# A change to a kernel

A Trainium2 kernel in Tile for eight cores. Each change is traced through the code before it is run; then its result is given, and at the end why.

## The inputs

From the reference program:

~~~python
kernel_name = 'mk_sandwich_d1_jaxref_r4_ffcc90'
~~~

The reference program's inputs, by name, type and shape, before any split over the cores:

~~~text
L0_attn_x: bfloat16 [4, 512, 512]
L0_attn_wq: bfloat16 [2048, 512]
L0_attn_wk: bfloat16 [512, 512]
L0_attn_wv: bfloat16 [512, 512]
L0_attn_wo: bfloat16 [512, 2048]
L0_attn_q_norm_w: bfloat16 [2048]
L0_attn_k_norm_w: bfloat16 [512]
L0_ffn_gate_w: bfloat16 [1408, 512]
L0_ffn_up_w: bfloat16 [1408, 512]
L0_ffn_down_w: bfloat16 [512, 1408]
L0_ffn_gate_s: bfloat16 [1408]
L0_ffn_up_s: bfloat16 [1408]
L0_ffn_down_s: bfloat16 [512]
~~~

## The kernel

This version passes the check below.

~~~python
import numpy as np
import concourse.bass as bass
import concourse.tile as tile
from concourse import mybir
from concourse.masks import make_identity
BF = mybir.dt.bfloat16
F32 = mybir.dt.float32
ALU = mybir.AluOpType
ACT = mybir.ActivationFunctionType
ENG = mybir.EngineType
AX = mybir.AxisListType
GROUPS = [list(range(8))]
JS = ("core_a", "core_b")
ALL = ("core_a", "core_b", "hbm")
NH = 32
ND = 4
NV = NH - ND
def decay_tables():
    s = np.arange(128)[:, None, None]
    off = np.array([0, 128, 256])[None, :, None]
    slope = (2.0 ** (-0.25 * np.arange(ND, NH)))[None, None, :]
    return np.exp(slope * (s - off - 64.0)).astype(np.float32)
def input_shard_spec():
    return {
        "L0_attn_x": (JS, None, None),
        "L0_attn_wq": (JS, "hbm"),
        "L0_attn_wk": (JS, "hbm"),
        "L0_attn_wv": (JS, "hbm"),
        "L0_attn_wo": ("hbm", JS),
        "L0_ffn_gate_w": (ALL, None),
        "L0_ffn_up_w": (ALL, None),
        "L0_ffn_gate_s": (ALL,),
        "L0_ffn_up_s": (ALL,),
        "L0_ffn_down_w": (ALL, None),
        "L0_ffn_down_s": (ALL,),
    }
def kernel(tc, ins, outs):
    with (
        tc.sbuf_pool(name="const", bufs=1) as cp,
        tc.sbuf_pool(name="work", bufs=4) as wp,
        tc.psum_pool(name="ps", bufs=4) as pp,
        tc.manual_schedule(),
    ):
        body(tc, ins, outs, cp, wp, pp)
def body(tc, ins, outs, cp, wp, pp):
    nc = tc.nc
    out = outs[0]
    X = ins["L0_attn_x"]
    par = nc.sync.partition_id() % 2
    def bank(dtype=F32, cols=512, tag="s"):
        return pp.tile([128, cols], dtype, name="ps" + tag, tag=tag, bufs=4 if tag == "s" else 2)
    ident = cp.tile([128, 128], BF, name="ident")
    make_identity(nc, ident[:])
    ones = cp.tile([128, 128], BF, name="ones")
    nc.vector.memset(ones[:], 1.0)
    junk_in = cp.tile([128, 512], BF, name="junk_in", tag="junk")
    nc.vector.memset(junk_in[:], 0.0)
    mhalf = cp.tile([128, 4], F32, name="mhalf")
    nc.vector.memset(mhalf[:], -0.5)
    blk = cp.tile([128, 2], BF, name="blk")
    nc.vector.memset(blk[:], 0.0)
    for h in range(2):
        nc.vector.memset(blk[64 * h:64 * h + 64, h:h + 1], 1.0)
    wk_n = cp.tile([128, 256], BF, name="wk_n")
    nc.scalar.dma_start(out=wk_n[:], in_=ins["L0_attn_wk"][:, :])
    xs = cp.tile([128, 4, 512], BF, name="xs")
    nc.sync.dma_start(
        out=xs[:, 0:2, :],
        in_=X[0, bass.ds((1 - par) * 128, 256), :].rearrange("(t p) d -> p t d", p=128))
    nc.sync.dma_start(out=xs[:, 2, :], in_=X[0, bass.ds((3 - par) * 128, 128), :])
    nc.sync.dma_start(out=xs[:, 3, :], in_=X[0, bass.ds(par * 128, 128), :])
    wq_n = cp.tile([128, 4, 256], BF, name="wq_n")
    wq_v = ins["L0_attn_wq"].rearrange("(h r d) m -> h d r m", h=2, r=4)
    for h in range(2):
        nc.scalar.dma_start(out=wq_n[64 * h:64 * h + 64], in_=wq_v[h])
    wv_n = cp.tile([128, 256], BF, name="wv_n")
    nc.scalar.dma_start(out=wv_n[:], in_=ins["L0_attn_wv"][:, :])
    ftab = nc.inline_tensor(decay_tables(), name="decays")
    fac = cp.tile([128, 3, NV], F32, name="fac")
    nc.sync.dma_start(out=fac[:], in_=ftab[:, :, :])
    warm = cp.tile([128, 1], F32, name="warm")
    nc.scalar.activation(warm[:], mhalf[:, 0:1], ACT.Exp)
    qn = cp.tile([32, 2, 64], BF, name="qn")
    kn = cp.tile([8, 2, 64], BF, name="kn")
    nc.sync.dma_start(
        out=qn[:], in_=ins["L0_attn_q_norm_w"].rearrange("(h o d) -> h o d", o=1, d=64)
        .to_broadcast([32, 2, 64]))
    nc.sync.dma_start(
        out=kn[:], in_=ins["L0_attn_k_norm_w"].rearrange("(h o d) -> h o d", o=1, d=64)
        .to_broadcast([8, 2, 64]))
    table = nc.inline_tensor(
        np.stack([np.zeros((128, 1)), np.ones((128, 1))]).astype(np.float32), name="parity")
    flag = cp.tile([128, 1], F32, name="flag")
    wo_n = cp.tile([128, 2, 512], BF, name="wo_n")
    gun = [cp.tile([88, 2, 512], BF, name=f"{nm}n") for nm in ("gate", "up")]
    sbc = [cp.tile([128, 176], BF, name=f"{nm}c") for nm in ("gate", "up")]
    dn = cp.tile([64, 1408], BF, name="dn", tag="dn")
    dc = cp.tile([128, 64], BF, name="dc")
    def late_loads(after):
        first = nc.sync.dma_start(
            out=wo_n[:], in_=ins["L0_attn_wo"].rearrange("(t p) c -> p t c", p=128))
        tc.add_manual_dep(
            first.ins, after.ins.name,
            mybir.DependencyInfo(mybir.DependencyClass.Sync, mybir.DependencyReason.DATA),
            reason="loads behind the gather")
        for i, nm in enumerate(("gate", "up")):
            nc.sync.dma_start(
                out=gun[i][:], in_=ins[f"L0_ffn_{nm}_w"].rearrange("(t p) d -> p t d", t=2))
            nc.sync.dma_start(
                out=sbc[i][:],
                in_=ins[f"L0_ffn_{nm}_s"].rearrange("(o p) -> o p", o=1).to_broadcast([128, 176]))
        nc.sync.dma_start(out=dn[:], in_=ins["L0_ffn_down_w"][:, :])
        nc.sync.dma_start(
            out=dc[:], in_=ins["L0_ffn_down_s"].rearrange("(o p) -> o p", o=1).to_broadcast([128, 64]))
        nc.sync.dma_start(
            out=flag[:], in_=table[bass.ds(par, 1), :, :].rearrange("a p o -> (a p) o"))
    sk = cp.tile([128, 256], BF, name="sk")
    sq = cp.tile([128, 1024], BF, name="sq")
    sv = cp.tile([128, 256], BF, name="sv")
    so = cp.tile([128, 1024], BF, name="so")
    sgu = cp.tile([128, 8, 176], BF, name="sgu")
    sd = cp.tile([128, 704], BF, name="sd")
    gk = cp.tile([128, 8, 256], BF, name="gk", tag="gk")
    gq = cp.tile([128, 8, 1024], BF, name="gq", tag="gq")
    gv = cp.tile([128, 8, 256], BF, name="gv", tag="gv")
    go = cp.tile([128, 8, 1024], BF, name="go")
    ggu = cp.tile([128, 8, 8, 176], BF, name="ggu")
    gd = cp.tile([128, 8, 704], BF, name="gd")
    st1 = cp.tile([128, 4, 6], F32, name="st1")
    mv1 = cp.tile([128, 4, 2], F32, name="mv1")
    sm1 = cp.tile([128, 1], F32, name="sm1")
    nm1 = cp.tile([128, 4], F32, name="nm1")
    hT = cp.tile([128, 4, 512], BF, name="hT")
    rs1 = cp.tile([128, 4], F32, name="rs1")
    ev1 = cp.tile([128, 4], F32, name="ev1")
    kraw = cp.tile([128, 4, 512], BF, name="kraw", tag="D")
    kT = cp.tile([128, 4, 512], BF, name="kT")
    ksq = cp.tile([128, 4, 512], BF, name="ksq", tag="C")
    rk = cp.tile([128, 4], F32, name="rk")
    V = [cp.tile([128, 8, 65], BF, name=f"V{i}") for i in range(5)]
    for i in range(4):
        nc.gpsimd.memset(V[i][:, :, 64:65], 1.0)
    dist = cp.tile([128, 3, 128], F32, name="dist")
    nc.gpsimd.iota(dist[:], [[128, 3], [1, 128]], base=0, channel_multiplier=-1,
                   allow_small_or_imprecise_dtypes=True)
    nc.gpsimd.affine_select(out=dist[:], in_=dist[:], pattern=[[128, 3], [1, 128]], base=0,
                            channel_multiplier=-1, compare_op=ALU.is_ge, fill=1.0e6)
    nc.gpsimd.affine_select(out=dist[:], in_=dist[:], pattern=[[-128, 3], [-1, 128]], base=256,
                            channel_multiplier=1, compare_op=ALU.is_ge, fill=1.0e6)
    dec = cp.tile([128, 3, ND, 128], BF, name="dec")
    frep = cp.tile([128, 3, NV, 65], BF, name="frep", tag="frep")
    wcol = cp.tile([128, 4, 4], F32, name="wcol")
    knt = cp.tile([128, 8], F32, name="knt")
    pieces = [(gk, sk), (gq, sq), (gv, sv), (go, so), (ggu, sgu), (gd, sd)]
    with tc.collective(
        replica_groups=GROUPS, shared_outs=[g[:] for g, _ in pieces], sems=len(pieces)
    ) as cc:
        def gather(n):
            g, src = pieces[n]
            cc.remote_dma_broadcast_einops(
                g[:], src[:], remote_sem=cc.sems[n],
                repeat="R p k f -> S p k R f" if g is ggu else "R p f -> S p R f")
            cc.wait_inc(cc.sems[n], 16, acquire=[g[:]])
        def transposes(blocks, tag="s"):
            pt = bank(BF, 1024, tag=tag)
            for o, src in blocks:
                p, n = src.shape[0], src.shape[1]
                nc.tensor.transpose(pt[0:n, o:o + p], src, ident[0:p, 0:p])
            return pt
        def spread_factors(u, q):
            sl = slice(7 * q, 7 * q + 7)
            nc.gpsimd.tensor_copy(frep[:, u, sl], fac[:, u, sl].unsqueeze(2).to_broadcast([128, 7, 65]))
        pt = transposes([(128 * k, wk_n[:, 128 * k:128 * k + 128]) for k in range(2)])
        nc.vector.tensor_copy(sk[:], pt[:, 0:256])
        gather(0)
        for k in range(2):
            pt = transposes([(128 * r, wq_n[:, r, 128 * k:128 * k + 128]) for r in range(4)])
            if k == 0:
                nc.vector.tensor_copy(sq[:, 0:512], pt[:, 0:512])
            else:
                late_loads(nc.scalar.copy(sq[:, 512:1024], pt[:, 0:512]))
        gather(1)
        svp = transposes([(128 * k, wv_n[:, 128 * k:128 * k + 128]) for k in range(2)], tag="f")
        for q in range(4):
            spread_factors(2, q)
        hn = [wp.tile([128, 512], BF, name="hn", bufs=4) for _ in range(4)]
        def bn(i):
            nc.vector.bn_stats(st1[:, i, :], xs[:, i, :])
        def ag(i):
            nc.vector.bn_aggr(mv1[:, i, :], st1[:, i, :])
        def neg(i):
            nc.vector.tensor_scalar(nm1[:, i:i + 1], mv1[:, i, 0:1], -1.0, None, op0=ALU.mult)
        def centre(i):
            nc.scalar.activation(hn[i][:], xs[:, i, :], ACT.Identity, bias=nm1[:, i:i + 1])
        def flip(i):
            pt = transposes([(128 * k, hn[i][:, 128 * k:128 * k + 128]) for k in range(4)])
            nc.vector.tensor_copy(hT[:, :, 128 * i:128 * i + 128],
                                  pt[:, 0:512].rearrange("p (k t) -> p k t", k=4))
        junk = bank(tag="O")
        def heat(n):
            for _ in range(n):
                nc.tensor.matmul(junk[:], lhsT=ones[:], rhs=junk_in[:], start=True, stop=True)
        heat(5)
        bn(0)
        bn(1)
        ag(0)
        neg(0)
        bn(2)
        ag(1)
        neg(1)
        ag(2)
        nc.scalar.activation(hn[3][:], xs[:, 3, :], ACT.Copy, accum_out=sm1[:])
        centre(0)
        nc.vector.tensor_scalar(hn[2][:], xs[:, 2, :], mv1[:, 2, 0:1], None, op0=ALU.subtract)
        nc.vector.tensor_scalar(nm1[:, 3:4], sm1[:], 1.0 / 512, None, op0=ALU.mult)
        nc.vector.tensor_scalar(hn[3][:], xs[:, 3, :], nm1[:, 3:4], None, op0=ALU.subtract)
        centre(1)
        flip(0)
        heat(1)
        flip(2)
        flip(3)
        flip(1)
        nc.scalar.copy(sv[:], svp[:, 0:256])
        gather(2)
        bn(3)
        ag(3)
        nc.vector.tensor_scalar(rs1[:], mv1[:, :, 1], 1e-5, None, op0=ALU.add)
        nc.vector.tensor_scalar(ev1[:], rs1[:], 1e-6, None, op0=ALU.mult)
        for q in range(4):
            spread_factors(1, q)
        nc.gpsimd.tensor_tensor(rs1[:], rs1[:], mhalf[:], op=ALU.pow)
        for j in range(4):
            ps = bank()
            for kt in range(4):
                nc.tensor.matmul(
                    ps[:], lhsT=gk[:, 2 * j + kt // 2, 128 * (kt % 2):128 * (kt % 2) + 128],
                    rhs=hT[:, kt, :], start=kt == 0, stop=kt == 3)
            nc.scalar.activation(ksq[:, j, :], ps[:], ACT.Square)
            nc.vector.tensor_copy(kraw[:, j, :], ps[:])
        def rsqrt(dst, scale, eps):
            nc.vector.scalar_tensor_tensor(dst, dst, scale, eps, op0=ALU.mult, op1=ALU.add)
            nc.gpsimd.tensor_tensor(dst, dst, mhalf[:, 0:dst.shape[1]], op=ALU.pow)
        def k_sums():
            hk = bank(tag="O")
            for t in range(4):
                for j in range(4):
                    c = (t * 4 + j) * 2
                    nc.tensor.matmul(hk[:, c:c + 2], lhsT=ksq[:, j, 128 * t:128 * t + 128],
                                     rhs=blk[:], start=True, stop=True)
            nc.vector.reduce_sum(rk[:], hk[:, 0:32].rearrange("p (t c) -> p t c", t=4), axis=AX.X)
            rsqrt(rk[:], 1.0 / 512, ev1[:])
        pt = bank(BF, 1024, tag="O")
        nc.tensor.transpose(pt[:, 0:32], qn[:].rearrange("h i d -> h (i d)"), ident[0:32, 0:32])
        nc.tensor.transpose(pt[:, 32:40], kn[:].rearrange("h i d -> h (i d)"), ident[0:8, 0:8])
        nc.vector.tensor_scalar(knt[:], pt[:, 32:40], 0.125, None, op0=ALU.mult)
        for h in range(2):
            sl = slice(64 * h, 64 * h + 64)
            qv = pt[sl, 0:32].rearrange("p (j h r) -> p j h r", j=4, h=2)[:, :, h, :]
            kv = knt[sl].rearrange("p (j h) -> p j h", h=2)[:, :, h:h + 1].to_broadcast([64, 4, 4])
            nc.vector.tensor_tensor(wcol[sl], qv, kv, op=ALU.mult)
        qT = [[None] * 4 for _ in range(2)]
        qsq, qw, rqs, hss = [None] * 2, [None] * 2, [None] * 2, [None] * 2
        for qt in range(2):
            qsq[qt] = [cp.tile([128, 512], BF, name=f"qsq{qt}{j}", tag=f"qsq{j}") for j in range(4)]
            qw[qt] = [cp.tile([128, 512], BF, name=f"qw{qt}{j}", tag=f"qw{j}") for j in range(4)]
        qps = {}
        def q_mm(qt, j, r0, r1):
            if r0 == 0:
                qps[qt, j] = bank(tag="f")
            ps = qps[qt, j]
            for r in range(r0, r1):
                for kt in range(4):
                    o = ((kt % 2) * 4 + r) * 128
                    nc.tensor.matmul(
                        ps[:, 128 * r:128 * r + 128], lhsT=gq[:, 2 * j + kt // 2, o:o + 128],
                        rhs=hT[:, kt, 256 + 128 * qt:384 + 128 * qt], start=kt == 0, stop=kt == 3)
        def q_evac(qt, j):
            ps = qps[qt, j]
            nc.scalar.activation(qsq[qt][j][:], ps[:], ACT.Square)
            nc.vector.tensor_tensor(
                qw[qt][j][:].rearrange("p (r t) -> p r t", r=4), ps[:].rearrange("p (r t) -> p r t", r=4),
                wcol[:, j, :].unsqueeze(2).to_broadcast([128, 4, 128]), op=ALU.mult)
        def q_sums(qt, tag):
            hs = bank(tag=tag)
            for j in range(4):
                for r in range(4):
                    c = (4 * j + r) * 2
                    nc.tensor.matmul(hs[:, c:c + 2], lhsT=qsq[qt][j][:, 128 * r:128 * r + 128],
                                     rhs=blk[:], start=True, stop=True)
            rq = cp.tile([128, 1], F32, name=f"rq{qt}")
            nc.vector.reduce_sum(rq[:], hs[:, 0:32], axis=AX.X)
            rsqrt(rq[:], 1.0 / 2048, ev1[:, 2 + qt:3 + qt])
            rqs[qt] = rq
        def spread(cols, nm, tag, copy):
            n = len(cols)
            dg = cp.tile([128, n, 128], BF, name=f"dg{nm}", tag=f"dg{n}")
            for t, c in enumerate(cols):
                nc.vector.tensor_scalar(dg[:, t, :], ident[:], c, None, op0=ALU.mult)
            sp = bank(tag=tag)
            nc.tensor.matmul(sp[:, 0:128 * n], lhsT=ones[:], rhs=dg[:].rearrange("p t c -> p (t c)"),
                             start=True, stop=True)
            b = cp.tile([128, n, 128], BF, name=f"sp{nm}", tag=f"sp{n}")
            copy(b[:].rearrange("p t c -> p (t c)"), sp[:, 0:128 * n])
            return b
        def q_scale(qt, tag, beside=lambda: None):
            rqb = spread([rqs[qt][:]], f"q{qt}", tag, nc.vector.tensor_copy)
            beside()
            for j in range(4):
                t = cp.tile([128, 512], BF, name=f"qT{qt}{j}")
                nc.vector.tensor_tensor(
                    t[:].rearrange("p (r t) -> p r t", r=4),
                    qw[qt][j][:].rearrange("p (r t) -> p r t", r=4),
                    rqb[:].to_broadcast([128, 4, 128]), op=ALU.mult)
                qT[qt][j] = t
        gv_v = gv[:].rearrange("p (j x) f -> p j x f", x=2)
        vps = {}
        def v_mm(i, k0, k1):
            if k0 == 0:
                vps[i] = bank(tag="f")
            for kt in range(k0, k1):
                nc.tensor.matmul(
                    vps[i][:], lhsT=hT[:, kt, 128 * i:128 * i + 128],
                    rhs=gv_v[:, :, kt // 2, 128 * (kt % 2):128 * (kt % 2) + 128],
                    start=kt == 0, stop=kt == 3)
        def v_evac(i):
            nc.scalar.activation(V[i][:, :, 0:64], vps[i][:].rearrange("p (g d) -> p g d", g=8),
                                 ACT.Copy, scale=rs1[:, i:i + 1])
        vd = {}
        for slot, u in ((0, 2), (1, 1), (2, 0), (3, 0), (4, 1)):
            vd[slot] = cp.tile([128, NV, 65], BF, name=f"vd{slot}")
        def v_decay(slot, u, j):
            g0, g1 = max(2 * j, ND // 4), 2 * j + 2
            sl = slice(4 * g0 - ND, 4 * g1 - ND)
            nc.vector.tensor_tensor(
                vd[slot][:, sl].rearrange("p (g r) d -> p g r d", r=4),
                V[slot][:, g0:g1, :].unsqueeze(2).to_broadcast([128, g1 - g0, 4, 65]),
                frep[:, u, sl].rearrange("p (g r) d -> p g r d", r=4), op=ALU.mult)
        def send_wo():
            for t in range(2):
                pt = transposes([(256 * r + 128 * t, wo_n[:, t, 128 * r:128 * r + 128]) for r in range(4)])
                nc.scalar.copy(
                    so[:].rearrange("p (r t f) -> p r t f", r=4, t=2)[:, :, t, :],
                    pt[:, 0:1024].rearrange("p (r t f) -> p r t f", r=4, t=2)[:, :, t, :])
            gather(3)
        def send_gu():
            for i in range(2):
                pt = transposes([(k * 176 + 88 * t, gun[i][:, t, 128 * k:128 * k + 128])
                                 for t in range(2) for k in range(4)], tag="O")
                pv = pt[:, 0:704].rearrange("p (k f) -> p k f", k=4)
                sb = sbc[i][:].unsqueeze(1).to_broadcast([128, 4, 176])
                if i == 0:
                    nc.vector.tensor_tensor(sgu[:, 0:4, :], pv, sb, op=ALU.mult)
                else:
                    nc.vector.scalar_tensor_tensor(sgu[:, 4:8, :], pv, 0.5, sb, op0=ALU.mult, op1=ALU.mult)
            gather(4)
        def send_d():
            pt = transposes([(64 * m, dn[:, 128 * m:128 * m + 128]) for m in range(11)], tag="O")
            nc.vector.tensor_tensor(
                sd[:].rearrange("p (m f) -> p m f", m=11), pt[:, 0:704].rearrange("p (m f) -> p m f", m=11),
                dc[:].unsqueeze(1).to_broadcast([128, 11, 64]), op=ALU.mult)
            gather(5)
        def k_scale(j):
            nc.vector.tensor_tensor(kT[:, j, :], kraw[:, j, :], rkb.rearrange("p t c -> p (t c)"), op=ALU.mult)
        q_mm(0, 0, 0, 4)
        q_evac(0, 0)
        k_sums()
        q_mm(0, 1, 0, 4)
        q_evac(0, 1)
        q_mm(0, 2, 0, 4)
        q_evac(0, 2)
        q_mm(0, 3, 0, 4)
        rkb = spread([rk[:, t:t + 1] for t in range(4)], "k", "O", nc.scalar.copy)[:]
        q_evac(0, 3)
        v_mm(0, 0, 4)
        for q in range(4):
            spread_factors(0, q)
        q_sums(0, "O")
        k_scale(0)
        v_evac(0)
        v_mm(1, 0, 4)
        v_evac(1)
        v_mm(2, 0, 2)
        k_scale(1)
        v_decay(0, 2, 0)
        q_scale(0, "O", lambda: v_mm(2, 2, 4))
        v_evac(2)
        send_wo()
        for h in range(ND):
            nc.scalar.activation(dec[:, 0:3, h, :], dist[:], ACT.Exp, scale=-(2.0 ** (-0.25 * h)))
        UNITS = (((0, 2), (1, 1), (2, 0)), ((3, 0), (4, 1)))
        a_t = [cp.tile([128, 2048], BF, name=f"a{qt}", tag=("gk", "gv")[qt]) for qt in range(2)]
        aT = [cp.tile([128, 16, 128], BF, name=f"aT{qt}", tag=("aT", "D")[qt]) for qt in range(2)]
        pairs = [(qt, j, n) for qt in range(2) for j in range(4) for n in range(len(UNITS[qt]))]
        sps, probs = {}, {}
        def scores(k):
            qt, j, n = pairs[k]
            slot = UNITS[qt][n][0] % 4
            sps[k] = []
            for h in range(2):
                sl = slice(64 * h, 64 * h + 64)
                ps = bank()
                nc.tensor.matmul(ps[:], lhsT=kT[sl, j, 128 * slot:128 * slot + 128],
                                 rhs=qT[qt][j][sl, :], start=True, stop=True)
                sps[k].append(ps)
        def exps(k):
            qt, j, n = pairs[k]
            u = UNITS[qt][n][1]
            for h in range(2):
                g = 2 * j + h
                p = wp.tile([128, 512], BF, name="p", bufs=12)
                nc.scalar.activation(p[:], sps[k][h][:], ACT.Exp)
                if 4 * g < ND:
                    nc.vector.tensor_tensor(
                        p[:], p[:], dec[:, u, 4 * g:4 * g + 4, :].rearrange("p r t -> p (r t)"), op=ALU.mult)
                elif u in (0, 2):
                    sgn = 1 if u == 0 else -1
                    pv = p[:].rearrange("p (r t) -> p r t", r=4)
                    nc.gpsimd.affine_select(
                        out=pv, in_=pv, pattern=[[0, 4], [sgn, 128]], base=0,
                        channel_multiplier=-sgn, compare_op=ALU.is_ge, fill=0.0)
                probs[qt, j, n, h] = p
        def pv(qt, j):
            for h in range(2):
                g = 2 * j + h
                O = bank(tag="O")
                for r in range(4):
                    for n, (slot, u) in enumerate(UNITS[qt]):
                        head = 4 * g + r
                        rhs = V[slot][:, g, :] if head < ND else vd[slot][:, head - ND, :]
                        nc.tensor.matmul(
                            O[:, 65 * r:65 * r + 65], lhsT=probs[qt, j, n, h][:, 128 * r:128 * r + 128],
                            rhs=rhs, start=n == 0, stop=n == len(UNITS[qt]) - 1)
                Ov = O[:, 0:260].rearrange("p (r c) -> p r c", c=65)
                rc = wp.tile([128, 4, 1], F32, name="rc", bufs=3)
                nc.vector.reciprocal(rc[:], Ov[:, :, 64:65])
                nc.vector.tensor_tensor(
                    a_t[qt][:, 256 * g:256 * g + 256].rearrange("p (r d) -> p r d", r=4),
                    Ov[:, :, 0:64], rc[:].to_broadcast([128, 4, 64]), op=ALU.mult)
        def flip_a(qt, j):
            pt = transposes([(128 * i, a_t[qt][:, 512 * j + 128 * i:512 * j + 128 * i + 128])
                             for i in range(4)], tag="f")
            nc.vector.tensor_copy(aT[qt][:, 4 * j:4 * j + 4, :],
                                  pt[:, 0:512].rearrange("p (i t) -> p i t", i=4))
        go_v = go[:].rearrange("p s (r f) -> p s r f", r=4)
        ggu_v = ggu[:].rearrange("p k s f -> p k (s f)")
        x1 = cp.tile([128, 2, 512], F32, name="x1", tag="C")
        fin = cp.tile([128, 2, 512], BF, name="fin", tag="dn")
        hd = cp.tile([128, 2, 11, 128], BF, name="hd", tag="frep")
        h2T = [cp.tile([128, 4, 128], BF, name=f"h2T{qt}") for qt in range(2)]
        ys = {}
        def mean_rstd(src, nm):
            st = cp.tile([128, 6], F32, name=f"st{nm}")
            mv = cp.tile([128, 2], F32, name=f"mv{nm}")
            rs = cp.tile([128, 1], F32, name=f"rs{nm}")
            nc.vector.bn_stats(st[:], src)
            nc.vector.bn_aggr(mv[:], st[:])
            nc.vector.tensor_scalar(rs[:], mv[:, 1:2], 1e-5, None, op0=ALU.add)
            nc.gpsimd.tensor_tensor(rs[:], rs[:], mhalf[:, 0:1], op=ALU.pow)
            return mv[:, 0:1], rs[:]
        def add_norm(dst, src, add, nm):
            m, rs = mean_rstd(src, nm)
            t = wp.tile([128, 512], F32, name="t", bufs=2)
            nc.vector.tensor_scalar(t[:], src, m, None, op0=ALU.subtract)
            nc.vector.scalar_tensor_tensor(dst, t[:], rs, add, op0=ALU.mult, op1=ALU.add)
        def proj_mm(qt, i0, i1, tag):
            if i0 == 0:
                ys[qt] = bank(tag=tag)
            for i in range(i0, i1):
                nc.tensor.matmul(ys[qt][:], lhsT=aT[qt][:, i, :],
                                 rhs=go_v[:, 2 * (i // 4):2 * (i // 4) + 2, i % 4, :],
                                 start=i == 0, stop=i == 15)
        def proj_norm(qt):
            add_norm(x1[:, qt, :], ys[qt][:], xs[:, 2 + qt, :], f"2{qt}")
            m, rs = mean_rstd(x1[:, qt, :], f"3{qt}")
            hn = wp.tile([128, 512], BF, name="hn", bufs=4)
            nc.vector.tensor_scalar(hn[:], x1[:, qt, :], m, None, op0=ALU.subtract)
            dg = cp.tile([128, 128], BF, name=f"dh{qt}")
            nc.vector.tensor_scalar(dg[:], ident[:], rs, None, op0=ALU.mult)
            return hn, dg
        def proj_flip(qt, hn, dg):
            pt = bank()
            for k in range(4):
                nc.tensor.matmul(pt[:, 128 * k:128 * k + 128], lhsT=hn[:, 128 * k:128 * k + 128],
                                 rhs=dg[:], start=True, stop=True)
            nc.vector.tensor_copy(h2T[qt][:], pt[:].rearrange("p (k t) -> p k t", k=4))
        def gate_up(qt, m0):
            n = min(2, 11 - m0)
            ps = bank()
            for gu in range(2):
                for e in range(n):
                    for k in range(4):
                        o = (2 * gu + e) * 128
                        nc.tensor.matmul(
                            ps[:, o:o + 128],
                            lhsT=ggu_v[:, 4 * gu + k, 128 * (m0 + e):128 * (m0 + e) + 128],
                            rhs=h2T[qt][:, k, :], start=k == 0, stop=k == 3)
            th = wp.tile([128, 256], F32, name="th", bufs=3)
            c = 128 * n
            nc.scalar.activation(th[:, 0:c], ps[:, 0:c], ACT.Tanh, scale=0.5)
            nc.vector.scalar_tensor_tensor(th[:, 0:c], th[:, 0:c], 1.0, ps[:, 0:c],
                                           op0=ALU.add, op1=ALU.mult)
            nc.vector.tensor_tensor(
                hd[:, qt, m0:m0 + n, :].rearrange("p m t -> p (m t)"), th[:, 0:c],
                ps[:, 256:256 + c], op=ALU.mult)
        def down_mm(qt):
            ys[qt] = bank(tag="O")
            for m in range(11):
                nc.tensor.matmul(ys[qt][:], lhsT=hd[:, qt, m, :],
                                 rhs=gd[:, :, 64 * m:64 * m + 64], start=m == 0, stop=m == 10)
        def v_flag():
            nc.vector.tensor_scalar(V[4][:], V[0][:], flag[:], None, op0=ALU.mult)
        def decays(qt, j):
            return [lambda slot=slot, u=u: v_decay(slot, u, j) for slot, u in UNITS[qt]]
        fill = {
            0: [lambda: v_decay(1, 1, 0), lambda: v_decay(2, 0, 0), lambda: k_scale(2), lambda: k_scale(3)],
            1: [lambda: q_mm(1, 0, 0, 4), lambda: q_evac(1, 0)],
            2: [send_gu] + decays(0, 1),
            3: [lambda: q_mm(1, 1, 0, 4), lambda: q_evac(1, 1)],
            5: [lambda: q_mm(1, 2, 0, 4), lambda: q_evac(1, 2)] + decays(0, 2),
            6: [lambda: q_mm(1, 3, 0, 4), lambda: q_evac(1, 3)],
            7: [lambda: q_sums(1, "f")],
            8: [send_d] + decays(0, 3),
            9: [lambda: v_mm(3, 0, 4), lambda: v_evac(3), lambda: q_scale(1, "f")],
            10: [v_flag] + [lambda: v_decay(4, 1, 0)],
            11: [lambda: v_decay(3, 0, 0)],
            12: decays(1, 1),
            13: decays(1, 2),
            14: [lambda: proj_mm(0, 0, 4, "f")] + decays(1, 3),
            15: [lambda: proj_mm(0, 4, 8, "f")],
            16: [lambda: proj_mm(0, 8, 12, "f")],
            17: [lambda: proj_mm(0, 12, 16, "f")],
        }
        scores(0)
        done = []
        for k, (qt, j, n) in enumerate(pairs):
            if k + 1 < len(pairs):
                scores(k + 1)
            exps(k)
            for f in fill.get(k, ()):
                f()
            if k > 0 and n == 0:
                pv(*pairs[k - 1][:2])
                done.append(pairs[k - 1][:2])
            elif n == 1 and done:
                flip_a(*done[-1])
        pv(1, 3)
        flip_a(1, 3)
        norm0 = proj_norm(0)
        proj_mm(1, 0, 16, "f")
        proj_flip(0, *norm0)
        gate_up(0, 0)
        gate_up(0, 2)
        norm1 = proj_norm(1)
        for m0 in (4, 6, 8, 10):
            gate_up(0, m0)
        down_mm(0)
        proj_flip(1, *norm1)
        gate_up(1, 0)
        gate_up(1, 2)
        add_norm(fin[:, 0, :], ys[0][:], x1[:, 0, :], "40")
    allo = cp.tile([128, 2, 8, 512], BF, name="allo", tag="gq")
    al_v = allo[:].rearrange("p q (j x) f -> p q j x f", x=2)
    with tc.collective(replica_groups=GROUPS, shared_outs=[allo[:]], sems=2) as cc:
        def finish(qt):
            cc.remote_dma_broadcast_einops(
                allo[:, qt], fin[:, qt, :], remote_sem=cc.sems[qt], repeat="R p f -> S p R f")
            cc.wait_inc(cc.sems[qt], 16, acquire=[allo[:, qt]])
            for x in range(2):
                row = (3 - x) * 128 if qt == 0 else x * 128
                eng = nc.sync if x == 0 or qt == 0 else nc.scalar
                eng.dma_start(out=out[:, row:row + 128, :].rearrange("j p f -> p j f"),
                              in_=al_v[:, qt, :, x, :])
        finish(0)
        for m0 in (4, 6, 8, 10):
            gate_up(1, m0)
        down_mm(1)
        add_norm(fin[:, 1, :], ys[1][:], x1[:, 1, :], "41")
        finish(1)
~~~

## The check

Each version is built for the chip and then run in the instruction-level simulator with its race detector on. The run must end, and the outputs must be finite and agree with the reference within bounds. A version can fail by a data race, a semaphore race, a deadlock, NaN or inf, wrong values, a read of memory that it has not written, or a refusal by the build. The simulator fills memory that was never written with NaN and refuses most reads of bytes that still belong to an earlier tile. Tile gives a tile its slot at its first write; tiles of one tag take their slots in the order in which the code first writes them, while other ready work may be reordered; a deadlock over slots is found when the kernel is built.

## Change 1, to the kernel above

~~~diff
--- before.py
+++ after.py
@@ -557,6 +557,16 @@
         proj_flip(1, *norm1)
         gate_up(1, 0)
         gate_up(1, 2)
+        fl = cp.tile([1, 1], mybir.dt.int32, name="fl")
+        nc.vector.memset(fl[:], 0)
+        bad = nc.values_load(fl[0:1, 0:1], engines=[ENG.PE, ENG.DVE, ENG.Activation, ENG.Pool], min_val=0, max_val=1, skip_runtime_bounds_check_because="a flag made of a comparison")
+        gate_up(1, 4)
+        gate_up(1, 6)
+        with tc.If(bad != 0):
+            proj_mm(0, 0, 16, "f")
+            n0 = proj_norm(0)
+            gate_up(0, 0)
+            down_mm(0)
         add_norm(fin[:, 0, :], ys[0][:], x1[:, 0, :], "40")
     allo = cp.tile([128, 2, 8, 512], BF, name="allo", tag="gq")
     al_v = allo[:].rearrange("p q (j x) f -> p q j x f", x=2)
@@ -571,7 +581,7 @@
                 eng.dma_start(out=out[:, row:row + 128, :].rearrange("j p f -> p j f"),
                               in_=al_v[:, qt, :, x, :])
         finish(0)
-        for m0 in (4, 6, 8, 10):
+        for m0 in (8, 10):
             gate_up(1, m0)
         down_mm(1)
         add_norm(fin[:, 1, :], ys[1][:], x1[:, 1, :], "41")
~~~

### Trace

1. The diff, in order.
 - Hunk 1a: a new tile `fl` [1,1] int32 in `cp`, a DVE memset to 0, and `nc.values_load` into registers of PE, DVE, Activation and Pool.
 - Hunk 1b: `gate_up(1, 4)` and `gate_up(1, 6)` move up from the second collective (PSUM tag "s", `th`, `hd`).
 - Hunk 1c: `with tc.If(bad != 0)` holds `proj_mm(0, 0, 16, "f")`, `proj_norm(0)`, `gate_up(0, 0)` and `down_mm(0)`: tags "f", "s" and "O", the tiles x1, `hd` and `t`, and the Python dict `ys`.
 - Hunk 2: the later loop keeps m0 = 8 and 10.

2. Who writes `fl` before the load? `nc.vector.memset(fl[:], 0)` writes the one word that `fl[0:1, 0:1]` reads, under the same name. The value is 0, within min 0 and max 1. Tile orders the load behind the memset. So `bad` is 0 on every core and every run, and `bad != 0` is false.

3. Do the moved calls still cover `hd[:, 1]`? The m0 values are 0 and 2 (old lines), 4 and 6 (moved), 8 and 10 (loop). With n = min(2, 11 - m0) the last writes one block, so blocks 0 to 10 are all written before `down_mm(1)`. Their operands `ggu_v` and `h2T[1]` come from `gather(4)` and `proj_flip(1, *norm1)`, both earlier. This place closes.

4. Engines inside the If: matmuls on PE, `bn_stats` and the elementwise work on DVE, Tanh on Activation, and `nc.gpsimd.tensor_tensor` with pow on SBUF tiles. All four engines are in the `engines` list, no DMA is issued inside, and Pool touches no PSUM. Operand legality shows no fault.

5. Space: the larger tiles come to about 203 KiB against about 208 KiB. In bytes: constants and weights 19344, send buffers 9344, gather buffers 74752, hT/kraw/kT/C 16384, V/dist/dec/frep 20728, hn 4096, qsq/qw/qT/spread 18944, vd 18200, p 12288, t/th 7168, aT 4096, h2T and dh 2560: 207904. Some 45 small tiles of about 32 bytes add near 1.5 KB, giving about 209400 of about 212,800. The growth is `fl`, and at most a second copy of the small `st20`-style tiles and `dh0`, well under 1 KB. It fits.

6. Does the skipped body leave state that later code relies on? Python traces the body whether or not the branch is taken. `proj_mm(0, 0, 16, "f")` runs `if i0 == 0: ys[qt] = bank(tag=tag)`, so `ys[0]` becomes a new "f" tile. Then `down_mm(0)` runs `ys[qt] = bank(tag="O")`, so `ys[0]` becomes a new "O" tile, whose only writers are the eleven matmuls inside the If.

7. The line after the If is `add_norm(fin[:, 0, :], ys[0][:], x1[:, 0, :], "40")`. It stands outside the block, so it always runs. It reads the If's "O" tile, not the tile that the earlier unconditional `down_mm(0)` filled. That earlier tile now has no reader.

8. Slots of tag "O", bufs = 2: `pv(1, 3)` takes A for h = 0 and B for h = 1, the unconditional `down_mm(0)` takes A, and the If's `down_mm(0)` takes B. At run time, with `bad` = 0, none of the eleven matmuls into B executes. Bank B still holds `pv(1, 3)`'s O, written in columns 0 to 259, with remains of older tiles beyond.

9. Could the bytes be right by chance, as a copy of the first result? No: the correct sum lies in A, while `bn_stats` in `mean_rstd` reads all 512 columns of B. The Trainium skill's PSUM page states that a bank's data persists until written, so nothing refreshes it. The first such read is of bytes that belong to an earlier tile.

10. Other effects of the skip: x1[:, 0, :] and `hd[:, 0]` keep their correct values from the unconditional calls, since those buffers are the same tiles. `n0` is never used. Only `ys[0]` is rebound.

11. Weighing: the rebound `ys[0]` is met on every schedule, since `bad` is constantly 0. The read should be refused as another tile's data. If it were let through, row 0's normalised values would be built from attention sums and be wrong. No cycle over slots appears in the printed lines. The forecast is a failing read at `add_norm` "40".

Verdict before the run: it reads memory that it has not written, or goes out of bounds (chance of passing: 4 in 100).

### Result

The version read memory that it had not written, or went out of bounds.

~~~text
concourse.bass_interp.WorkerFailure: Worker process crashed during simulation: 2 (exit code 1), 3 (exit code 1), 5 (exit code 1), 7 (exit code 1)
Worker 2 raised RuntimeError: Attempt to read data for psum tensor psO_1543 (id: 119) accessed memory that's potentially conflicting with
- psO_235 (line 51, id: 5)
- psO_833 (line 51, id: 61)
- psO_1172 (line 51, 
~~~

## Trying a fix

Steps 6 and 7 found this fault: `psO_1543` is the tile made by the `down_mm(0)` under `tc.If(bad != 0)`, never filled because `bad` is 0. The listed `psO_235`, `psO_833` and `psO_1172` are earlier holders of its bytes, each created at line 51.

~~~diff
--- before.py
+++ after.py
@@ -503,6 +503,6 @@
                 hd[:, qt, m0:m0 + n, :].rearrange("p m t -> p (m t)"), th[:, 0:c],
                 ps[:, 256:256 + c], op=ALU.mult)
-        def down_mm(qt):
-            ys[qt] = bank(tag="O")
+        def down_mm(qt, y=None):
+            ys[qt] = bank(tag="O") if y is None else y
             for m in range(11):
                 nc.tensor.matmul(ys[qt][:], lhsT=hd[:, qt, m, :],
@@ -563,9 +563,10 @@
         gate_up(1, 4)
         gate_up(1, 6)
+        y0 = ys[0]
         with tc.If(bad != 0):
             proj_mm(0, 0, 16, "f")
             n0 = proj_norm(0)
             gate_up(0, 0)
-            down_mm(0)
+            down_mm(0, y0)
         add_norm(fin[:, 0, :], ys[0][:], x1[:, 0, :], "40")
     allo = cp.tile([128, 2, 8, 512], BF, name="allo", tag="gq")
~~~

`y0` is the tile filled by the unconditional `down_mm(0)`. The redo overwrites it, starting at m = 0, and `ys[0]` names it again after the block, so both paths leave all 512 columns written. One "O" tile fewer is made and no SBUF is added. The tile now lives across the branch, but nothing inside needs an "O" slot. A fault behind the first read remains possible, though none shows in the code. Chance of passing: 88 in 100.

The patched version passed the check.

The run confirms that the refused read is gone and that the outputs agree with the reference when the arm is skipped. Since `fl` is always 0, the overwrite of `y0` in the taken arm was not exercised, and the patched version was not run on a chip. The patch cures the fault: `add_norm` "40" again reads the sum of the unconditional `down_mm(0)`. The redo and the moved calls stay, and no part of the change is given up.

## Why change 1 failed

The deciding rule, in the code and the check: a tile read after an arm must be written on the skipped path too. Before the change, the unconditional `down_mm(0)` was the last to bind `ys[0]`. A chip would not refuse the read: the Trainium skill's PSUM page says that nothing resets PSUM data within a process, so whatever the slot last held would be normalised without an error. Nothing in the code makes that the right sum; whether it would be wrong depends on which of the two "O" slots the arm's tile gets.

The trace in hindsight. The forecast before the first run was right, and steps 6 and 7 decided it. Step 5 says "Some 45 small tiles"; the printed code gives 37, `fl` included, with `rc` counted three times, which leaves the fit unchanged. Step 8 says the arm's tile takes "B". That was a guess about slot choice. Step 8 names the stale contents by that guess, and the "No" of step 9 and the attention sums of step 11 rest on it: if the arm's tile shared the slot of the unconditional `down_mm(0)`, the stale bytes would be the correct sum, and only the refusal of the read would be left. The result settles that the read is refused rather than let through as wrong values. The patched version passes with the arm still skipped, which agrees with step 7 on the rebound name.

To carry over. When a kernel adds a runtime If whose arm calls a helper that rebinds a Python name to a new tile, check which tile every later read of that name gets, and whether the skipped path writes it.
